# A change to a kernel

A Trainium2 kernel in raw Bass. Each change is traced through the code before it is run; then its result is given, and at the end why.

## The inputs

From the reference program:

~~~python
kernel_name = 'mk_seq_preln_d1_jaxref_r4_b359d8'
~~~

The reference program's inputs, by name, type and shape:

~~~text
L0_attn_x: float32 [16, 512, 256]
L0_attn_W_attn: float32 [256, 768]
L0_attn_b_attn: float32 [768]
L0_attn_W_proj: float32 [256, 256]
L0_attn_b_proj: float32 [256]
L0_ffn_ln_scale: float32 [256]
L0_ffn_ln_bias: float32 [256]
L0_ffn_gate_w: float32 [8, 256]
L0_ffn_Wg: float32 [8, 256, 512]
L0_ffn_Wu: float32 [8, 256, 512]
L0_ffn_Wd: float32 [8, 512, 256]
L0_ffn_sWg: float32 [256, 512]
L0_ffn_sWu: float32 [256, 512]
L0_ffn_sWd: float32 [512, 256]
~~~

## The kernel

This version passes the check below. Parts that the changes do not touch are left out, as marked.

~~~python
from contextlib import ExitStack
import numpy as np
import concourse.bass as bass
from concourse import mybir
F32 = mybir.dt.float32
F32R = mybir.dt.float32r
F16 = mybir.dt.float16
BF16 = mybir.dt.bfloat16
I32 = mybir.dt.int32
ALU = mybir.AluOpType
ACT = mybir.ActivationFunctionType
AX_X = mybir.AxisListType.X
RMAX = bass.bass_isa.ReduceOp.max
P = 128
BEFORE_MAX = 38
EPS = 1e-5
# ... lines 17 to 22 stand in the diff
        self.sem, self.base, self.n = sem, 0, 0
    def link(self, engine, instruction):
        instruction.then_inc(self.sem, 1)
        self.n += 1
        engine.wait_ge(self.sem, self.base + self.n)
def some(value):
    return not isinstance(value, int) or value > 0
def build(nc, x, w_attn, b_attn, w_proj, b_proj, ln_scale, ln_bias, gate_w, Wg, Wu, Wd, sWg, sWu, sWd, rope, out):
    NTOK, C = x.shape
    T = 512
    NB = NTOK // T
    NT = T // P
    H = 16
    HD = C // H
    GH = 4
    NG = H // GH
    UN = 10
    LOADS = 18 * 16
    E = Wg.shape[0]
    HID = Wg.shape[2]
    TILES = NTOK // P
    BLOCKS = (2 * NTOK + E * (P - 1)) // P
    BLOCKS += BLOCKS % 2
    CC, HC = C // P, HID // P
    WG, WU, WD = 0, 2 * CC * HID, 4 * CC * HID
    SLOT = 4 * CC * HID + 2 * HC * C
    def scratch(name, shape, dt):
        return nc.dram_tensor(name, shape, dt, kind="Internal").ap()
    x1_d = scratch("x1_d", (NTOK, C), F32)
    xhl_d = scratch("xhl_d", (NTOK + P, 2 * C), F16)
    tok_d = scratch("tok_d", (P * BLOCKS, 2), I32)
    xv = x.rearrange("(b t p) c -> b p t c", t=NT, p=P)
    x1v = x1_d.rearrange("(b j t p) c -> b j p t c", j=2, t=2, p=P)
    xhlv = xhl_d[0:NTOK].rearrange("(b j t p) c -> b j p t c", j=2, t=2, p=P)
    with ExitStack() as ctx:
        def sb(name, shape, dt):
            return ctx.enter_context(nc.sbuf_tensor(name, shape, dt))
        ctx_a = ctx.enter_context(ExitStack())
        def sb_a(name, shape, dt):
            return ctx_a.enter_context(nc.sbuf_tensor(name, shape, dt))
        def sem(name):
            return ctx.enter_context(nc.semaphore(name))
        bank = [ctx.enter_context(nc.psum_tensor(f"bank{i}", [P, 512], F32)) for i in range(8)]
        ps_s, ps_t, ps_o, ps_q, ps_m, ps_y = bank[0:2], bank[2:4], bank[4], bank[5], bank[6], bank[7]
        ident_h = sb("ident_h", [P, P], F16)
        wsh = sb("wsh", [P, SLOT], F16)
# ... lines 69 to 76 stand in the diff
        inv = sb("inv", [P, 3, 4], F32)
        wsc = sb("wsc", [P, 3, 4], F32)
        run3 = sb("run3", [P, 3], F32)
        silu_s = sb("silu_s", [P, 2], F32)
        h_s = sb("h_s", [P, 2], F32)
        y_s = sb("y_s", [P, 2], F32)
        lg_s = sb("lg_s", [P, 1], F32)
        gate_t = sb("gate_t", [P, CC, E], F32)
        gs_t = sb("gs_t", [P, 2 * CC, E], F32)
        gate_hl = sb("gate_hl", [P, 2, CC, E], F16)
        lns = sb("lns", [P, 2, CC], F32)
        ones_f = sb("ones_f", [P, P], F32)
        sgb = sb("sgb", [P, 2, E], F32)
        cs = sb_a("cs", [P, 2, 256], F32)
        bvb = sb_a("bvb", [P, C], F32)
        bpb = sb_a("bpb", [P, C], F32)
        wa = early[:, 0:9 * C].rearrange("p (k n) -> p k n", k=3)
        shared_raw = early[:, 0:SLOT // 2]
        wah = sb_a("wah", [P, 2, 3 * C], F32R)
        wal = sb_a("wal", [P, 2, 3 * C], F32R)
        wp = sb_a("wp", [P, 2, C], F32)
        bcol = sb_a("bcol", [P, 4], F32)
        qk_max = sb_a("qk_max", [P, 2], F32)
        qk_top = sb_a("qk_top", [P, 2], F32)
        qk_inv = sb_a("qk_inv", [P, 2], F32)
        qk_scale = sb_a("qk_scale", [P, 2], F32)
        exp_scale = sb_a("exp_scale", [P, 1], F32)
        rope_t = early[:, 9 * C:15 * C].rearrange("p (a k n) -> p a k n", a=2, k=3)
        x_in = sb_a("x_in", [P, 2, NT, C], F32)
        xn = sb_a("xn", [P, NT, C], F32)
        st6 = sb_a("st6", [P, NT, 6], F32)
        mv = sb_a("mv", [P, NT, 2], F32)
        rstd = sb_a("rstd", [P, NT], F32)
        shift = sb_a("shift", [P, NT], F32)
        xh = sb_a("xh", [P, 2, T], F32R)
        xl = sb_a("xl", [P, 2, T], F32R)
        qkh = sb_a("qkh", [P, 4, T], F16)
        qkl = sb_a("qkl", [P, 4, T], F16)
        q_op = sb_a("q_op", [P, H // 2, T], F16)
        k_op = sb_a("k_op", [P, H, T], F16)
        v_op = sb_a("v_op", [P, 2, NT, H, 32], F32)
        mx = sb_a("mx", [P, 2, NT, GH], F32)
        prob = sb_a("prob", [P, 2, UN, 512], F32)
        o_t = sb_a("o_t", [P, 2, NG, T], F32)
        rec = sb_a("rec", [P, 2, H], F32)
        y = sb_a("y", [P, 2, C], F32)
        y_t = sb_a("y_t", [P, 2, 2, P], F32)
        xres = sb_a("xres", [P, NT, C], F32)
        x1 = sb_a("x1", [P, 2, 2, C], F32)
        st6b = sb_a("st6b", [P, 2, 6], F32)
        mvb = sb_a("mvb", [P, 2, 2], F32)
# ... lines 128 to 133 stand in the diff
        xrow = sb("xrow", [P, 2, 2 * C], F16)
        xt = sb("xt", [P, 2, 2 * CC, P], F16)
        sg = sb("sg", [P, 2, HID], F32)
        hb = sb("hb", [P, HID], F32)
        hth = sb("hth", [P, HC, P], F16)
        htl = sb("htl", [P, HC, P], F16)
        ysb = sb("ysb", [P, 2, C], F32)
        x1t = sb("x1t", [P, 2, C], F32)
        spare = wbuf[:, (E - 1) * SLOT:]
        lrow = spare[:, 0:4 * 4 * 2 * C].rearrange("p (a t n) -> p a t n", a=4, t=4)
        xtl = spare[:, 4 * 4 * 2 * C:4 * 4 * 2 * C + 2 * 2 * 2 * CC * P].rearrange(
            "p (a t c n) -> p a t c n", a=2, t=2, c=2 * CC)
        zero_h = sb("zero_h", [P, 2 * C], F16)
        ones_b = sb("ones_b", [P, P], BF16)
        before_b = sb("before_b", [P, P], BF16)
        rvar = sb("rvar", [P, 2, TILES], F32)
        rhalf = sb("rhalf", [P, TILES], F32)
        lg = sb("lg", [P, TILES, E], F32)
        lg2 = sb("lg2", [P, TILES, E], F32)
        tmp = sb("tmp", [P, TILES, E], F32)
        oh = sb("oh", [P, 2, TILES, E], F32)
        sel = sb("sel", [P, TILES, E], BF16)
        m12 = sb("m12", [P, 4, TILES], F32)
        rw = sb("rw", [P, 6, TILES], F32)
        iota_e = sb("iota_e", [P, E], F32)
        iota_j = sb("iota_j", [P, TILES], F32)
        iota_b = sb("iota_b", [1, BLOCKS], F32)
# ... lines 161 to 164 left out
        slot_i = sb("slot_i", [P, 2, TILES], I32)
        row_i = sb("row_i", [P, 3, 2, TILES], I32)
        dest_i = sb("dest_i", [P, TILES, 2], I32)
        tok_w = sb("tok_w", [P, TILES, 2, 2], I32)
        tok_rows = sb("tok_rows", [P, BLOCKS, 2], I32)
        no_tok = sb("no_tok", [P, BLOCKS, 2], I32)
# ... lines 171 to 173 left out
        blk_off = sb("blk_off", [1, BLOCKS], I32)
        to_col = sb("to_col", [P, 2, 2], I32)
        tw_col = sb("tw_col", [P, 2, 4], I32)
        ga_col = sb("ga_col", [P, 2, 1], I32)
        ad_col = sb("ad_col", [P, 2, 1], I32)
# ... lines 179 to 182 left out
        names = ("k_zeroed const_in w_in x_in0 x_in1 res_in ops0 ops1 ops2 ops3 "
                 "pool_const attn_w qk_topped biascols scales_done "
                 "xn_done shift_done xnT_in xh_done xl_done qk_in qkh_done qkl_done v_in v_done "
                 "s_in max_done m_in m_done t_in exp_done sel_done pv_in o_done "
# ... lines 187 to 195 left out
                 "weights_done pool_passed sp_passed dve_passed").split()
        S = {n: sem(n) for n in names}
# ... lines 198 to 224 left out
        def batches(engine, body, link=None, links=0):
# ... lines 226 to 230 left out
            with engine.Fori(0, LOOPS) as i:
                if link:
                    link.base = i * links
                body(2 * i + 3, 1, **full)
                body(2 * i + 4, 0, **full)
            if link:
                assert link.n - before == links, link.n - before
                link.base, link.n = 0, before + LOOPS * links
# ... lines 239 to 256 left out
        def shared_blocks(engine, body, beside=None, first=None, second=None, middle=None, link=None, links=0):
# ... lines 258 to 267 left out
            with engine.Fori(0, E // 2) as i:
                if link:
                    link.base = i * links
# ... lines 271 to 274 left out
            if link:
                assert link.n - before == links, link.n - before
                link.base, link.n = 0, before + E // 2 * links
# ... lines 278 to 302 left out
        def power_scale(dve, link, r):
            link.link(dve, nc.vector.tensor_scalar(top[:, r], top[:, r], 1e-9, None, ALU.max))
            link.link(dve, nc.vector.tensor_scalar(top[:, r].bitcast(I32), top[:, r].bitcast(I32), 0x7F800000,
                                                   None, ALU.bitwise_and))
            link.link(dve, nc.vector.reciprocal(inv[:, r], top[:, r]))
            link.link(dve, nc.vector.tensor_scalar(wsc[:, r], inv[:, r], 2.0 ** 14, None, ALU.mult))
        def scale_columns(dve, link, r):
            power_scale(dve, link, r)
            nc.vector.tensor_scalar(silu_s[:, r:r + 1], top[:, r, 0:1], 2.0 ** -25, None, ALU.mult)
            nc.vector.tensor_scalar(h_s[:, r:r + 1], inv[:, r, 0:1], 2.0 ** -28, None, ALU.mult)
            link.link(dve, nc.vector.scalar_tensor_tensor(out=y_s[:, r:r + 1], in0=top[:, r, 0:1],
                                                          scalar=2.0 ** -11, in1=top[:, r, 1:2],
                                                          op0=ALU.mult, op1=ALU.mult))
            link.link(dve, nc.vector.tensor_tensor(y_s[:, r:r + 1], y_s[:, r:r + 1], top[:, r, 2:3], ALU.mult))
# ... lines 317 to 320 left out
        def _(sp):
            def load_x(b, par):
                sp.dma_start(x_in[:, par], xv[b]).then_inc(x_loaded[par], 16)
            def load_group(n, g):
                j = g // 2
                sp.wait_ge(S["qkl_done"], 4 * n + 2 * j + 2)
                sp.sem_inc(S["sp_passed"], 1)
                if some(4 * UN * n + UN * (g + 1) - 4 * UN):
                    sp.wait_ge(S["t_in"], 4 * UN * n + UN * (g + 1) - 4 * UN)
                    sp.sem_inc(S["sp_passed"], 1)
                r0 = 64 * (g % 2)
                for quad, (qs, ks) in enumerate(((qkh, qkh), (qkh, qkl), (qkl, qkh))):
                    for t in range(2):
                        sp.dma_start(q_op[32 * quad:32 * quad + 32, 2 * g + t, :],
                                     qs[r0 + 32 * t:r0 + 32 * t + 32, 2 * j, :]).then_inc(ops_in[g], 16)
                    for h in range(GH):
                        row = 32 * quad + HD * (h % 2)
                        sp.dma_start(k_op[row:row + HD, GH * g + h, :],
# ... lines 339 to 341 left out
            sp.dma_start(wa[0:1, 2, :], b_attn.unsqueeze(0)).then_inc(S["w_in"], 16)
            sp.dma_start(cs[:], rope.unsqueeze(0).broadcast_to([P, 2, 256])).then_inc(S["w_in"], 16)
            load_x(0, 0)
            load_x(1, 1)
            sp.dma_start(bvb[:], b_attn[2 * C:].unsqueeze(0).broadcast_to([P, C])).then_inc(S["const_in"], 16)
            sp.dma_start(bpb[:], b_proj.unsqueeze(0).broadcast_to([P, C])).then_inc(S["const_in"], 16)
# ... lines 348 to 355 left out
            for k, (src, n) in enumerate(((sWg, HID), (sWu, HID), (sWd, C))):
                sp.dma_start(shared_raw[:, k * CC * HID:(k + 1) * CC * HID].rearrange("p (c n) -> p c n", n=n),
                             src.rearrange("(c p) n -> p c n", p=P)).then_inc(S["shw_in"], 16)
            def store_half(b, j):
                sp.wait_ge(S["lo_done"], 2 * b + j + 1)
                sp.sem_inc(S["sp_passed"], 1)
# ... lines 362 to 364 left out
            def body(b, par, cur, prev, prev2, nxt, nxt2):
                if nxt2:
                    sp.wait_ge(S["xn_done"], b + 1)
                    sp.sem_inc(S["sp_passed"], 1)
                    load_x(b + 2, par)
                if prev:
                    if some(2 * (b - 1)):
                        sp.wait_ge(S["x1_done"], 2 * (b - 1))
                        sp.sem_inc(S["sp_passed"], 1)
# ... lines 374 to 391 left out
            def rows(n, par):
                if some(n - 1):
                    sp.wait_ge(S["xT_in"], n - 1)
                    sp.sem_inc(S["sp_passed"], 1)
                sp.dma_start(xrow[:, par], xhl_d[bass.ds(n * P, P), :]).then_inc(row_loaded[par], 16)
            def residual_rows(n, par):
                if some(n - 1):
                    sp.wait_ge(S["y_out"], n - 1)
                    sp.sem_inc(S["sp_passed"], 1)
                sp.dma_start(x1t[:, par], x1_d[bass.ds(n * P, P), :]).then_inc(x1_loaded[par], 16)
            def logit_rows(q, buf):
                if some(2 * q - 6):
                    sp.wait_ge(S["lxT_in"], 2 * q - 6)
                    sp.sem_inc(S["sp_passed"], 1)
# ... lines 406 to 419 left out
            def body(n, par, half, prev, with_logits):
# ... lines 421 to 424 left out
                if prev:
                    sp.wait_ge(S["y_out"], n)
                    sp.sem_inc(S["sp_passed"], 1)
# ... lines 428 to 431 left out
            def load_matrix(e, k):
                if some(48 * e + 16 * k):
                    sp.wait_ge(S["w_exp"], 48 * e + 16 * k)
                    sp.sem_inc(S["sp_passed"], 1)
                (off, n), src = MATS[k], (Wg, Wu, Wd)[k]
                dst = wraw[:, bass.ds(e + 1, 1), off // 2:off // 2 + n]
                w = src[bass.ds(e, 1)].rearrange("o (c p) n -> p (o c) n", p=P)
                sp.dma_start(dst.rearrange("p o (c n) -> p (o c) n", n=w.shape[2]), w).then_inc(S["w_exp"], 16)
# ... lines 440 to 449 left out
                for k in range(6):
                    body(6 * i + (ROUTE_END + k), k % 2, 0, True, False)
                    load_matrix(2 * i + (E // 2 + k // 3), k % 3)
            with sp.Fori(E // 4, E // 2) as i:
                for k in range(6):
                    body(6 * i + (ROUTE_END + k), k % 2, 0, True, False)
            for n in range(MAX_END, SPLIT_AT):
                body(n, n % 2, 0, True, False)
            with sp.Fori(0, E // 2 - 1) as i:
                for k in range(4):
                    body(4 * i + (SPLIT_AT + k), k % 2, 0, True, False)
            for n in range(TILES - 4, TILES):
                if n == TILES - 1:
                    sp.wait_ge(scattered[0], 16 * TILES)
                    sp.wait_ge(scattered[1], 16 * TILES)
                    sp.dma_start(tok_rows[:].rearrange("p n o -> p (n o)"), tok_d.rearrange("(p n) o -> p (n o)", p=P)
                                 ).then_inc(S["rows_in"], 16)
                body(n, n % 2, 0, True, False)
            n = TILES - 1
            sp.wait_ge(S["y_out"], n + 1)
            sp.dma_start(out[n * P:(n + 1) * P, :], ysb[:, n % 2]).then_inc(y_stored[n % 2], 16)
        @block.gpsimd
        def _(pool):
            link = Count(S["pool_link"])
            nc.gpsimd.memset(wa[:, 2, :], 0.0).then_inc(S["pool_const"], 1)
            link.link(pool, nc.gpsimd.memset(ident[:], 0.0))
# ... lines 476 to 488 stand in the diff
            pool.wait_ge(S["pool_const"], 4)
            k_sel = k_op[96:128].rearrange("p (g h) n -> p g h n", h=GH)
            nc.gpsimd.affine_select(out=k_sel, in_=k_sel, compare_op=ALU.not_equal, fill=-SHIFT_UNIT, base=0,
                                    pattern=[[0, NG], [-1, GH], [0, T]],
                                    channel_multiplier=1).then_inc(S["pool_const"], 1)
            pool.wait_ge(S["pool_const"], 5)
            def input_rstd(n):
                pool.wait_ge(S["var_done"], n + 1)
                pool.sem_inc(S["pool_passed"], 1)
                nc.gpsimd.tensor_tensor(rstd[:], mv[:, :, 1], neghalf[:], ALU.pow).then_inc(S["rstd_done"], 1)
            input_rstd(0)
            pool.wait_ge(S["attn_w"], 1)
            nc.gpsimd.partition_all_reduce(qk_top[:], qk_max[:], P, RMAX).then_inc(S["qk_topped"], 1)
            input_rstd(1)
            def residual_rstd(bp, j):
                pool.wait_ge(S["varb_done"], 2 * bp + j + 1)
                pool.sem_inc(S["pool_passed"], 1)
                nc.gpsimd.tensor_tensor(rstdb[:], mvb[:, :, 1], neghalf[:, 0:2],
                                        ALU.pow).then_inc(S["rstdb_done"], 1)
            def select(G, u, half):
                pool.wait_ge(S["exp_done"], UN * G + u + 1)
                pool.sem_inc(S["pool_passed"], 1)
                bankv = prob[:, half, u, :]
                if u < 4:
                    v, pat = bankv[:, 0:P], [[1, P]]
                elif u < 8:
# ... lines 515 to 517 left out
                nc.gpsimd.affine_select(out=v, in_=v, compare_op=ALU.is_ge, fill=0.0, base=0, pattern=pat,
                                        channel_multiplier=-1).then_inc(S["sel_done"], 1)
            def body(b, par, cur, prev, prev2, nxt, nxt2):
                for g in range(NG):
# ... lines 522 to 524 left out
                    for s in range(UN):
# ... lines 526 to 529 left out
                        if prev:
                            for t in range(NT):
                                if (g, s) == X_BIAS[t]:
                                    if t == 0:
                                        pool.wait_ge(S["const_in"], 48)
                                        pool.wait_ge(S["res_in"], 16 * b)
                                        pool.sem_inc(S["pool_passed"], 1)
                                    last = nc.gpsimd.tensor_tensor(xres[:, t], xres[:, t], bpb[:], ALU.add)
# ... lines 538 to 545 left out
                        if not cur and (g, s) == PREP_TOP:
                            pool.wait_ge(S["gprep"], 1)
                            nc.gpsimd.partition_all_reduce(top[:, 1:3, :], top[:, 1:3, :], P, RMAX
# ... lines 549 to 558 left out
            nc.gpsimd.iota(no_tok[:, :, 0], [[0, BLOCKS]], base=NTOK, channel_multiplier=1).then_inc(S["bconst"], 1)
            nc.gpsimd.memset(ones_b[:], 1.0)
            nc.gpsimd.memset(zeros[:], 0.0)
            nc.gpsimd.iota(iota_e[:], [[1, E]], base=0, channel_multiplier=0, allow_small_or_imprecise_dtypes=True)
            nc.gpsimd.iota(iota_j[:], [[P, TILES]], base=0, channel_multiplier=0,
                           allow_small_or_imprecise_dtypes=True)
            for k in range(2):
                nc.gpsimd.iota(tok_w[:, :, k, 0], [[P, TILES]], base=0, channel_multiplier=1)
            link.link(pool, nc.gpsimd.memset(before_b[:], 1.0))
            link.link(pool, nc.gpsimd.affine_select(out=before_b[:], in_=before_b[:], compare_op=ALU.is_gt,
                                                    fill=0.0, base=0, pattern=[[1, P]], channel_multiplier=-1))
            nc.gpsimd.iota(iota_b[:], [[1, BLOCKS]], base=0, channel_multiplier=0,
# ... lines 571 to 577 left out
            def scatter(t, par, i):
                if some(32 * i):
                    pool.wait_ge(scattered[par], 32 * i)
                    pool.sem_inc(S["pool_passed"], 1)
# ... lines 582 to 585 left out
                pool.sem_inc(S["pool_passed"], 1)
# ... lines 587 to 596 left out
            nc.gpsimd.partition_all_reduce(top[:, 0, 0:3], run3[:], P, RMAX).then_inc(S["topped"], 1)
# ... lines 598 to 602 left out
            def gather(n, par):
                pool.wait_ge(S["xT_in"], n - 1)
                pool.sem_inc(S["pool_passed"], 1)
# ... lines 606 to 608 left out
                pool.sem_inc(S["pool_passed"], 1)
# ... lines 610 to 613 left out
            def add(n, par):
# ... lines 615 to 617 left out
                pool.sem_inc(S["pool_passed"], 1)
                if some(n - N_SH):
                    pool.wait_ge(S["y_added"], 16 * (n - N_SH))
                    pool.sem_inc(S["pool_passed"], 1)
                pool.wait_ge(S["y_out"], n + 1)
                pool.sem_inc(S["pool_passed"], 1)
                pool.indirect_dma_start(
                    out=out, out_offset=bass.IndirectOffsetOnAxis(ap=ad_col[:, par, :], axis=0),
                    in_=ysb[:, par], in_offset=None, compute_op=ALU.add).then_inc(S["y_added"], 16)
# ... lines 627 to 630 left out
            for n in range(N_SH, N_SH + 2):
                gather(n + 4, n % 2)
                add(n, n % 2)
            with pool.Fori(0, BLOCKS // 2 - 3) as i:
                for par in range(2):
                    gather(2 * i + (N_SH + 6 + par), par)
                    add(2 * i + (N_SH + 2 + par), par)
            for n in range(N_ALL - 4, N_ALL):
                add(n, n % 2)
            pool.wait_ge(S["y_added"], 16 * BLOCKS)
        @block.scalar
        def _(act):
            def normalise(n, par, t):
                if t == 0:
                    act.wait_ge(S["shift_done"], n + 1)
                    if some(2 * n):
                        act.wait_ge(S["xnT_in"], 2 * n)
                last = nc.scalar.activation(xn[:, t], x_in[:, par, t], ACT.Identity, bias=shift[:, t:t + 1],
                                            scale=rstd[:, t:t + 1])
                if t == NT - 1:
                    last.then_inc(S["xn_done"], 1)
            def xn_high(n, c, src=ps_q):
                act.wait_ge(S["xnT_in"], 2 * n + c + 1)
                if some(4 * n):
                    act.wait_ge(S["qk_in"], 4 * n)
                nc.scalar.copy(xh[:, c, :], src[:]).then_inc(S["xh_done"], 1)
            def qk_high(n, i, src=ps_q):
                act.wait_ge(S["qk_in"], 4 * n + i + 1)
                for g in (0, 1) if i < 2 else (2, 3):
                    if some(LOADS * n):
                        act.wait_ge(ops_in[g], LOADS * n)
                nc.scalar.activation(qkh[:, i, :], src[:], ACT.Identity,
                                     bias=bcol[:, i:i + 1]).then_inc(S["qkh_done"], 1)
            def prologue():
                act.wait_ge(S["pool_const"], 4)
                for t in range(NT):
                    normalise(0, 0, t)
                for c in range(2):
                    xn_high(0, c, XN_BANK[c])
                act.wait_ge(S["scales_done"], 1)
                for i in range(4):
                    qk_high(0, i, QK_BANK[i])
# ... lines 673 to 684 stand in the diff
                    act.wait_ge(xhl_stored[j], 16 * bp)
                nc.scalar.activation(xhl[:, j, :, 0, :], xf[:], ACT.Copy, scale=X_SCALE
                                     ).then_inc(S["hi_done"], 1)
            def body(b, par, cur, prev, prev2, nxt, nxt2):
                for g in range(NG):
                    G = 4 * b + g
                    has1 = (cur or g < 1) and (prev or g >= 1)
                    has2 = (cur or g < 2) and (prev or g >= 2)
                    for s in range(UN):
                        if s == M_ROWS and has1:
                            act.wait_ge(S["m_in"], G)
                            pair = 2 * ((g - 1) % 4)
                            nc.scalar.activation(
                                q_op[96:96 + GH, pair:pair + 2, :],
                                ps_m[0:GH, :].unsqueeze(1).broadcast_to([GH, 2, T]),
                                ACT.Copy, scale=1.0 / SHIFT_UNIT).then_inc(S["m_done"], 1)
                        if s >= LAG - UN and has1:
                            exponentials(G - 1, s + UN - LAG, (g - 1) % 2)
                        elif s < LAG - UN and has2:
                            exponentials(G - 2, s + 2 * UN - LAG, g % 2)
                        if s == O_OUT and has2:
                            opar = par if g >= 2 else 1 - par
                            nb = b if g >= 2 else b - 1
                            act.wait_ge(S["pv_in"], G - 1)
                            if some(4 * (nb - 1)):
                                act.wait_ge(S["ot_in"], 4 * (nb - 1))
                            nc.scalar.copy(o_t[:, opar, (g - 2) % 4, :], ps_o[:]).then_inc(S["o_done"], 1)
# ... lines 712 to 734 left out
                        if not cur and (g, s) in PREP_HIGH:
# ... lines 736 to 738 left out
                            nc.scalar.activation(wsh[:, off:off + n], shared_raw[:, off // 2:off // 2 + n], ACT.Copy,
                                                 scale=wsc[:, 1, m:m + 1]).then_inc(S["shsplit_done"], 1)
# ... lines 741 to 748 left out
            def silu(n, par, r):
# ... lines 750 to 752 left out
                nc.scalar.activation(sg[:, par], ps_g[:], ACT.Silu, scale=silu_s[:, r:r + 1]
# ... lines 754 to 766 left out
            def second(e, k):
                off, n = MATS[k]
                act.wait_ge(S["wlo_done"], 3 * e + 1)
                nc.scalar.activation(wbuf[:, bass.ds(e * SLOT + off, n)],
                                     wraw[:, bass.ds(e + 1, 1), off // 2:off // 2 + n],
                                     ACT.Copy, scale=wsc[:, 0, k:k + 1]).then_inc(S["whi_done"], 1)
# ... lines 773 to 782 left out
            def result(n, par):
# ... lines 784 to 786 left out
                nc.scalar.activation(ysb[:, par], ps_z[:, 0:C], ACT.Copy, scale=row_w[:, bass.ds(n - N_SH, 1)]
# ... lines 788 to 798 left out
        def _(dve):
# ... lines 800 to 809 left out
            def variance(n):
                dve.wait_ge(S["stats_taken"], n + 1)
                dve.sem_inc(S["dve_passed"], 1)
# ... lines 813 to 815 left out
                nc.vector.tensor_scalar(mv[:, :, 1], mv[:, :, 1], EPS, None,
                                        ALU.add).then_inc(S["var_done"], 1)
# ... lines 818 to 821 left out
            def xn_low(n, c, src=ps_q):
                dve.wait_ge(S["xh_done"], 2 * n + c + 1)
                nc.vector.tensor_tensor(xl[:, c, :], src[:], xh[:, c, :].bitcast(F32),
                                        ALU.subtract).then_inc(S["xl_done"], 1)
            def qk_low(n, i, src=ps_q):
                dve.wait_ge(S["qkh_done"], 4 * n + i + 1)
                nc.vector.scalar_tensor_tensor(out=qkl[:, i, :], in0=src[:], scalar=bcol[:, i:i + 1],
                                               in1=qkh[:, i, :], op0=ALU.add,
                                               op1=ALU.subtract).then_inc(S["qkl_done"], 1)
            def values(n, par, j, src=ps_q):
# ... lines 832 to 834 left out
                for t in range(2):
                    last = nc.vector.tensor_tensor(
                        v_op[:, par, 2 * j + t, :, 0:HD],
                        src[:, 256 * t:256 * t + 256].rearrange("p (h d) -> p h d", d=HD),
                        bvb[:].rearrange("p (h d) -> p h d", d=HD), ALU.add)
                last.then_inc(S["v_done"], 1)
            def prologue():
                nc.vector.memset(k_op[:], 0.0).then_inc(S["k_zeroed"], 1)
# ... lines 843 to 854 left out
                cosv = cs[:, 0:1, :].broadcast_to([P, 3, 256])
                sinv = cs[:, 1:2, :].broadcast_to([P, 3, 256])
# ... lines 857 to 861 left out
                link.link(dve, nc.vector.tensor_tensor(od, od, rope_t[:, 0], ALU.add))
# ... lines 863 to 868 left out
                link.link(dve, nc.vector.tensor_scalar(qk_top[:].bitcast(I32), qk_top[:].bitcast(I32),
                                                       0x7F800000, None, ALU.bitwise_and))
                link.link(dve, nc.vector.reciprocal(qk_inv[:], qk_top[:]))
                link.link(dve, nc.vector.tensor_scalar(qk_scale[:], qk_inv[:], 16.0, None, ALU.mult))
                nc.vector.scalar_tensor_tensor(out=exp_scale[:], in0=qk_top[:, 0:1], scalar=1.0 / 256,
                                               in1=qk_top[:, 1:2], op0=ALU.mult, op1=ALU.mult)
                for s in range(2):
                    w_s = wa[:, :, 256 * s:256 * s + 256]
                    last = nc.vector.tensor_scalar(w_s, w_s, qk_scale[:, s:s + 1], None, ALU.mult)
                last.then_inc(S["attn_w"], 1)
                dve.wait_ge(S["biascols"], 1)
                nc.vector.tensor_copy(bcol[:], ps_m[:, 0:4])
                link.link(dve, nc.vector.tensor_copy(wah[:], wa[:, 0:2, :]))
                nc.vector.tensor_tensor(wal[:], wa[:, 0:2, :], wah[:].bitcast(F32),
                                        ALU.subtract).then_inc(S["scales_done"], 1)
            def prologue_qkv():
                dve.wait_ge(S["const_in"], 48)
                for c in range(2):
                    xn_low(0, c, XN_BANK[c])
                for i in range(2):
                    qk_low(0, i, QK_BANK[i])
                for j in range(2):
                    values(0, 0, j, V_BANK[j])
                for i in range(2, 4):
                    qk_low(0, i, QK_BANK[i])
                stats(1, 1, 0)
                stats(1, 1, 1)
                variance(1)
                input_shift(1)
            prologue()
# ... lines 899 to 910 stand in the diff
                    top(0, 384, dst[:, 2, u - 4:u - 3])
# ... lines 912 to 919 stand in the diff
                dve.wait_ge(S["ot_in"], k + 1)
                ov = ps_y[:].rearrange("p (h d) -> p h d", d=32)
                link.link(dve, nc.vector.reciprocal(rec[:, q % 2], ov[:, :, HD]))
                if some(2 * bp + q // 2):
                    dve.wait_ge(S["yT_in"], 2 * bp + q // 2)
                nc.vector.tensor_tensor(y[:, q % 2].rearrange("p (h d) -> p h d", d=HD), ov[:, :, 0:HD],
                                        rec[:, q % 2].unsqueeze(2).broadcast_to([P, H, HD]),
                                        ALU.mult).then_inc(S["y_done"], 1)
            def residual(bp, j):
                k = 2 * bp + j
                dve.wait_ge(S["pr_in"], k + 1)
                dve.wait_ge(S["xb_done"], bp + 1)
                if some(16 * bp):
                    dve.wait_ge(x1_stored[j], 16 * bp)
                nc.vector.tensor_tensor(x1[:, j].rearrange("p t c -> p (t c)"), ps_m[:],
                                        xres[:, 2 * j:2 * j + 2].rearrange("p t c -> p (t c)"), ALU.add
                                        ).then_inc(S["x1_done"], 1)
            def residual_stats(bp, j):
                dve.wait_ge(S["x1_done"], 2 * bp + j + 1)
                for t in range(2):
                    last = nc.vector.bn_stats(st6b[:, t], x1[:, j, t])
                last.then_inc(S["x1_taken"], 1)
            def residual_variance(bp, j):
                dve.wait_ge(S["x1_taken"], 2 * bp + j + 1)
                dve.sem_inc(S["dve_passed"], 1)
                for t in range(2):
                    last = nc.vector.bn_aggr(mvb[:, t], st6b[:, t])
                link.link(dve, last)
                link.link(dve, nc.vector.tensor_copy(var_all[:, bass.ds(NT * bp + 2 * j, 2)], mvb[:, :, 1]))
                nc.vector.tensor_scalar(mvb[:, :, 1], mvb[:, :, 1], EPS, None,
                                        ALU.add).then_inc(S["varb_done"], 1)
# ... lines 951 to 965 left out
            def prepare_maxima():
                dve.wait_ge(S["shw_in"], 48)
                dve.wait_ge(S["misc_in"], 48)
                link.link(dve, nc.vector.memset(top[:], 0.0))
                nc.vector.memset(run3[:], 0.0)
                nc.vector.tensor_reduce(top[:, 1, 0:3], shared_raw.rearrange("p (m n) -> p m n", m=3), AX_X,
# ... lines 972 to 977 left out
                nc.vector.tensor_reduce(top[:, 2, 0:1], gs_t[:, 0:CC], mybir.AxisListType.XY, ALU.max,
                                        apply_absolute_value=True).then_inc(S["gprep"], 1)
            def prepare_scales():
# ... lines 981 to 983 left out
                nc.vector.tensor_scalar(lg_s[:], top[:, 2, 0:1], 2.0 ** -25, None, ALU.mult)
# ... lines 985 to 1053 left out
            def per_tile(v):
                return v.unsqueeze(2).broadcast_to([P, TILES, E])
            def per_expert(v):
                return v.unsqueeze(1).broadcast_to([P, TILES, E])
            def step(instruction):
                link.link(dve, instruction)
            def route_logits():
# ... lines 1061 to 1065 left out
                step(V.tensor_tensor(lg[:], lg[:], per_expert(sgb[:, 1]), ALU.add))
            def largest(k, src):
                step(V.tensor_reduce(m12[:, k], src[:], AX_X, ALU.max))
                step(V.tensor_tensor(tmp[:], src[:], per_tile(m12[:, k]), ALU.is_equal))
                step(V.scalar_tensor_tensor(out=tmp[:], in0=tmp[:], scalar=-float(E), in1=per_expert(iota_e[:]),
                                            op0=ALU.mult, op1=ALU.add))
            def one_hot(k):
                step(V.tensor_reduce(rw[:, 0], tmp[:], AX_X, ALU.min))
                step(V.tensor_scalar(rw[:, 0], rw[:, 0], float(E), None, ALU.add))
                step(V.tensor_tensor(oh[:, k], per_expert(iota_e[:]), per_tile(rw[:, 0]), ALU.is_equal))
                if k == 0:
                    step(V.scalar_tensor_tensor(out=lg2[:], in0=oh[:, 0], scalar=MASKED, in1=lg[:], op0=ALU.mult,
                                                op1=ALU.add))
            def choose():
                V.tensor_tensor(sel[:], oh[:, 0], oh[:, 1], ALU.add).then_inc(S["sel_ready"], 1)
                step(V.tensor_tensor(tmp[:], lg[:], per_tile(m12[:, 0]), ALU.subtract))
                V.tensor_tensor(m12[:, 2], m12[:, 1], m12[:, 0], ALU.subtract).then_inc(S["exp_in"], 1)
            def weigh():
                dve.wait_ge(S["exp_out"], 1)
                step(V.tensor_reduce(rw[:, 0], tmp[:], AX_X, ALU.add))
                step(V.reciprocal(rw[:, 1], rw[:, 0]))
                step(V.tensor_tensor(rw[:, 2], m12[:, 3], rw[:, 1], ALU.mult))
                step(V.scalar_tensor_tensor(out=rw[:, 3], in0=rw[:, 1], scalar=EPS, in1=rw[:, 2], op0=ALU.add,
                                            op1=ALU.add))
# ... lines 1090 to 1093 left out
            def count():
                dve.wait_ge(S["ranks_in"], 1)
                totals = ps_r[1][:].rearrange("p (t e) -> p e t", e=E)
                for e in range(E):
                    last = V.tensor_tensor_scan(out=incl[:, e], data0=totals[:, e], data1=zeros[:], initial=0.0,
                                                op0=ALU.add, op1=ALU.add)
                step(last)
            def count_blocks():
                cmp = lg2[:].rearrange("p t e -> p (t e)").rearrange("p (e t) -> p e t", e=E)
                step(V.tensor_tensor(cmp, incl[:, :, TILES - 1:TILES].broadcast_to([P, E, TILES]),
                                     iota_j[:].unsqueeze(1).broadcast_to([P, E, TILES]), ALU.is_gt))
                step(V.tensor_reduce(nblk[:, 0], cmp, AX_X, ALU.add))
                step(V.tensor_tensor_scan(out=nblk[:, 1], data0=nblk[:, 0], data1=zeros[:, 0:E], initial=0.0,
                                          op0=ALU.add, op1=ALU.add))
                step(V.tensor_tensor(nblk[:, 2], nblk[:, 1], nblk[:, 0], ALU.subtract))
                step(V.tensor_scalar(nblk[:, 3], nblk[:, 2], float(P), None, ALU.mult))
            def rows_in_order():
                step(V.tensor_tensor(lg[:], inclt, ps_r[1][:].rearrange("p (t e) -> p t e", e=E), ALU.subtract))
                step(V.tensor_tensor(lg[:], lg[:], ranks, ALU.add))
                step(V.tensor_tensor(lg[:], lg[:], per_expert(nblk[:, 3]), ALU.add))
            def place():
                for k in range(2):
                    step(V.tensor_tensor(lg2[:], oh[:, k], lg[:], ALU.mult))
                    step(V.tensor_reduce(slot_f[:, k], lg2[:], AX_X, ALU.add))
# ... lines 1118 to 1120 left out
                V.scalar_tensor_tensor(out=dest_i[:].rearrange("p t k -> p k t"), in0=row_i[:, 0],
                                       scalar=float(BLOCKS), in1=row_i[:, 1],
                                       op0=ALU.mult, op1=ALU.add).then_inc(S["slots_done"], 1)
            def experts_of_blocks():
                step(V.tensor_tensor(blk_cmp[:], iota_b[:].unsqueeze(2).broadcast_to([1, BLOCKS, E - 1]),
                                     nblk[0:1, 1, 0:E - 1].unsqueeze(1).broadcast_to([1, BLOCKS, E - 1]),
                                     ALU.is_ge))
                step(V.tensor_reduce(blk_f[:], blk_cmp[:], AX_X, ALU.add))
# ... lines 1129 to 1133 left out
            step(V.tensor_scalar(rvar[:, 0], var_all[:], EPS, None, ALU.add))
            step(V.reciprocal(rvar[:, 1], rvar[:, 0]))
            step(V.tensor_tensor(rvar[:, 0], rvar[:, 1], var_all[:], ALU.mult))
            V.tensor_scalar(rvar[:, 0], rvar[:, 0], EPS, None, ALU.add).then_inc(S["route_var"], 1)
# ... lines 1138 to 1161 left out
            def result(n, par, half):
# ... lines 1163 to 1166 left out
                nc.vector.scalar_tensor_tensor(out=ysb[:, par], in0=ps_z[:, 0:C], scalar=y_s[:, 1:2],
                                               in1=x1t[:, par], op0=ALU.mult, op1=ALU.add
# ... lines 1169 to 1181 left out
            def first(e, k):
                dve.wait_ge(S["w_exp"], 48 * e + 48)
                off, n = MATS[k]
                link.link(dve, nc.vector.tensor_reduce(
                    top[:, 0, k:k + 1], wraw[:, bass.ds(e + 1, 1), off // 2:off // 2 + n].rearrange(
                        "p o n -> p (o n)"), AX_X, ALU.max, apply_absolute_value=True))
                link.link(dve, nc.vector.tensor_tensor(run3[:, k:k + 1], run3[:, k:k + 1], top[:, 0, k:k + 1],
                                                       ALU.max))
                nc.vector.sem_inc(S["wmax_done"], 1)
# ... lines 1191 to 1224 left out
        def _(pe):
            def transpose_xn(n, c, out=None):
# ... lines 1227 to 1233 left out
                for t in range(NT):
                    last = nc.tensor.transpose(out[:, P * t:P * (t + 1)], xn[:, t, P * c:P * (c + 1)], ident[:])
# ... lines 1236 to 1263 left out
                for t in range(2):
                    tok = slice(P * (2 * j + t), P * (2 * j + t + 1))
                    last = products(out[:, 256 * t:256 * t + 256],
                                    [((xh[:, c, tok], xl[:, c, tok]),
                                      (wah[:, c, 2 * C:], wal[:, c, 2 * C:])) for c in range(2)])
                last.then_inc(S["v_in"], 1)
            def prologue():
                for c in range(2):
                    transpose_xn(0, c, XN_BANK[c])
                pe.wait_ge(S["attn_w"], 2)
                pe.wait_ge(S["pool_const"], 3)
                for i in range(4):
                    col = 256 * (i % 2) + P * (i // 2)
                    last = nc.tensor.matmul(ps_m[:, i:i + 1], wa[0:1, 2, col:col + P], one[0:1, :],
                                            start=True, stop=True)
                last.then_inc(S["biascols"], 1)
                pe.wait_ge(S["scales_done"], 1)
                for i in range(2):
                    project_qk(0, i, QK_BANK[i])
                for j in range(2):
                    project_v(0, j, V_BANK[j])
                for i in range(2, 4):
                    project_qk(0, i, QK_BANK[i])
            prologue()
            def scores(b, G, g, u):
                if u == 0:
                    pe.wait_ge(ops_in[g], LOADS * (b + 1))
# ... lines 1291 to 1314 stand in the diff
                    pe.wait_ge(S["m_done"], G - 1)
                if g == 0:
                    if some(2 * (b - 1)):
                        pe.wait_ge(S["x1_done"], 2 * (b - 1))
                if g == 3:
                    if some(2 * (b - 1) + 1):
                        pe.wait_ge(S["x1_done"], 2 * (b - 1) + 1)
                for q in range(NT):
                    last = nc.tensor.transpose(ps_m[0:GH, P * q:P * (q + 1)], mx[:, (g - 1) % 2, q, :], ident[:])
                last.then_inc(S["m_in"], 1)
            def shifted(G, gg, u):
                if u == 0:
                    pe.wait_ge(S["m_done"], G + 1)
                if some(UN * G + u - 1):
                    pe.wait_ge(S["exp_done"], UN * G + u - 1)
                out = ps_t[u % 2]
                def mm(h, k, lo, start, stop):
                    n = T - P * k
                    return nc.tensor.matmul(out[:, lo:lo + n], k_op[:, GH * gg + h, P * k:P * (k + 1)],
                                            q_op[:, 2 * gg + h // 2, P * k:], start=start, stop=stop)
                if u < 4:
                    last = mm(u, 0, 0, True, True)
                elif u < 8:
                    mm(u - 4, 1, 0, True, False)
                    last = mm(u - 4, 3, 384, False, True)
                else:
                    mm(2 * (u - 8), 2, 0, True, False)
                    last = mm(2 * (u - 8) + 1, 2, 256, False, True)
                last.then_inc(S["t_in"], 1)
            def mix(G, gg, vpar, nb, piece):
# ... lines 1345 to 1351 left out
                for h in range(GH):
                    unit, lo = ((h, 0), (4 + h, 0), (8 + h // 2, 256 * (h % 2)), (4 + h, 384))[k]
                    n = T - P * k
                    last = nc.tensor.matmul(ps_o[32 * h:32 * h + 32, P * k:], v_op[:, vpar, k, GH * gg + h, :],
                                            pr[:, unit, lo:lo + n], start=(piece == 0), stop=(piece == 3))
                if piece == 3:
                    last.then_inc(S["pv_in"], 1)
            def transpose_o(bp, opar, q):
# ... lines 1360 to 1368 left out
                for g in range(NG):
                    last = nc.tensor.transpose(ps_y[:, P * g:P * (g + 1)], o_t[:, opar, g, P * q:P * (q + 1)],
                                               ident[:])
                last.then_inc(S["ot_in"], 1)
            def transpose_y(bp, j):
                pe.wait_ge(S["y_done"], 4 * bp + 2 * j + 2)
                for t in range(2):
                    for c in range(2):
                        last = nc.tensor.transpose(ps_y[:, P * (2 * t + c):P * (2 * t + c + 1)],
                                                   y[:, t, P * c:P * (c + 1)], ident[:])
# ... lines 1379 to 1482 left out
            def transpose_hidden(n):
# ... lines 1484 to 1486 left out
                for k in range(HC):
                    last = nc.tensor.transpose(ps_h[:, P * k:P * (k + 1)], hb[:, P * k:P * (k + 1)], ident[:])
# ... lines 1489 to 1521 left out
            def beside(n):
                if n == RANKS_AT:
                    pe.wait_ge(S["sel_ready"], 1)
                    flat = sel[:].rearrange("p t e -> p (t e)")
# ... lines 1526 to 1533 left out
            offset = [pe.alloc_register("offset_even"), pe.alloc_register("offset_odd")]
            offset_down = pe.alloc_register("offset_down")
            def at(register):
                return pe.snap(register, min_val=0, max_val=(E - 1) * SLOT)
            def routed(n, par, half, prev, nxt):
# ... lines 1539 to 1545 left out
                if nxt:
                    pe.reg_load(offset[1 - par], blk_off[0:1, bass.ds(n - (N_SH - 1), 1)])
# ... lines 1548 to 1550 left out
            pe.reg_load(offset[0], blk_off[0:1, 0:1])
# ... lines 1552 to 1563 left out
def kernel(**inputs):
# ... lines 1565 to 1572 left out
    for name in ("in_L0_ffn_ln_scale", "in_L0_ffn_ln_bias"):
        arrays[name] = np.ascontiguousarray(arrays[name].reshape(-1, P).T)
# ... lines 1575 to 1582 left out
~~~

## The check

Each version is built for the chip and then run in the instruction-level simulator with its race detector on. The run must end, and the outputs must be finite and agree with the reference within bounds. A version can fail by a data race, a semaphore race, a deadlock, NaN or inf, wrong values, a read of memory that it has not written, or a refusal by the build. The simulator fills memory that was never written with NaN and refuses most reads of bytes that still belong to an earlier tile.

## Change 1, to the kernel above

~~~diff
--- before.py
+++ after.py
@@ -17,6 +17,7 @@
 X_SCALE = 2048.0
 SHIFT_UNIT = 32768.0
 MASKED = -1e30
+LEAST = -3e38
 DVE_LINKS = 18
 class Count:
     def __init__(self, sem):
@@ -69,8 +70,6 @@
         var_all = sb("var_all", [P, TILES], F32)
         early = sb("early", [P, SLOT // 2 + 3 * 256], F32)
         ident = sb("ident", [P, P], F32)
-        ident_b = sb("ident_b", [P, P], BF16)
-        mask = sb("mask", [P, P], BF16)
         one = sb("one", [P, 1], F32)
         neghalf = sb("neghalf", [P, 4], F32)
         top = sb("top", [P, 3, 4], F32)
@@ -128,6 +127,8 @@
         rstdb = sb_a("rstdb", [P, 2], F32)
         xf = sb_a("xf", [P, 2, C], F32)
         xhl = sb_a("xhl", [P, 2, 2, 2, C], F16)
+        causal = sb_a("causal", [P, T], F32)
+        masked_s = sb_a("masked_s", [P, T], BF16)
         ctx_a.close()
         wbuf = sb("wbuf", [P, (E + 1) * SLOT], F16)
         wraw = wbuf[:].bitcast(F32).rearrange("p (s n) -> p s n", s=E + 1)
@@ -476,13 +477,13 @@
             link.link(pool, nc.gpsimd.affine_select(
                 out=ident[:], in_=ident[:], compare_op=ALU.not_equal, fill=1.0, base=0,
                 pattern=[[-1, P]], channel_multiplier=1))
-            nc.gpsimd.tensor_copy(ident_b[:], ident[:])
             nc.gpsimd.tensor_copy(ident_h[:], ident[:])
             nc.gpsimd.memset(one[:], 1.0)
             nc.gpsimd.memset(ones_f[:], 1.0)
             nc.gpsimd.memset(neghalf[:], -0.5).then_inc(S["pool_const"], 1)
-            link.link(pool, nc.gpsimd.memset(mask[:], 0.0))
-            nc.gpsimd.affine_select(out=mask[:], in_=mask[:], compare_op=ALU.is_ge, fill=MASKED, base=0,
+            link.link(pool, nc.gpsimd.memset(causal[:], 0.0))
+            diagonal = causal[:, T - P:]
+            nc.gpsimd.affine_select(out=diagonal, in_=diagonal, compare_op=ALU.is_ge, fill=MASKED, base=0,
                                     pattern=[[-1, P]], channel_multiplier=1).then_inc(S["pool_const"], 1)
             nc.gpsimd.memset(q_op[:], 0.0).then_inc(S["pool_const"], 1)
             pool.wait_ge(S["k_zeroed"], 1)
@@ -673,12 +674,14 @@
                 for t in range(NT):
                     normalise(1, 1, t)
             prologue()
+            exp_by = act.alloc_register("exp_by")
+            act.reg_load(exp_by, exp_scale[0:1, 0:1])
             def exponentials(G, u, half):
                 if u == 0 and some(G - 1):
                     act.wait_ge(S["pv_in"], G - 1)
                 act.wait_ge(S["t_in"], UN * G + u + 1)
                 nc.scalar.activation(prob[:, half, u, :], ps_t[u % 2][:], ACT.Exp,
-                                     scale=exp_scale[:]).then_inc(S["exp_done"], 1)
+                                     scale=exp_by).then_inc(S["exp_done"], 1)
             def residual_high(bp, j):
                 act.wait_ge(S["xf_done"], 2 * bp + j + 1)
                 if some(16 * bp):
@@ -899,12 +902,16 @@
             prologue_qkv()
             def row_max(G, g, u):
                 dve.wait_ge(S["s_in"], UN * G + u + 1)
+                dve.sem_inc(S["dve_passed"], 1)
                 if u == 0:
                     if some(G - 1):
                         dve.wait_ge(S["m_in"], G - 1)
+                        dve.sem_inc(S["dve_passed"], 1)
                 src, dst = ps_s[u % 2], mx[:, g % 2]
                 def top(lo, n, out):
-                    return nc.vector.tensor_reduce(out, src[:, lo:lo + n], AX_X, ALU.max)
+                    return nc.vector.tensor_tensor_reduce(
+                        out=masked_s[:, lo:lo + n], in0=src[:, lo:lo + n], in1=causal[:, T - n:], scale=1.0,
+                        scalar=LEAST, op0=ALU.add, op1=ALU.max, accum_out=out)
                 if u < 4:
                     last = top(0, 512, dst[:, 3, u:u + 1])
                 elif u < 8:
@@ -912,8 +919,8 @@
                     last = top(384, 128, dst[:, 0, u - 4:u - 3])
                 else:
                     c = 2 * (u - 8)
-                    last = nc.vector.tensor_reduce(dst[:, 1, c:c + 2],
-                                                   src[:].rearrange("p (h n) -> p h n", h=2), AX_X, ALU.max)
+                    top(0, 256, dst[:, 1, c:c + 1])
+                    last = top(256, 256, dst[:, 1, c + 1:c + 2])
                 last.then_inc(S["max_done"], 1)
             def divide(bp, q):
                 k = 4 * bp + q
@@ -1291,24 +1298,19 @@
                 if some(UN * G + u - 1):
                     pe.wait_ge(S["max_done"], UN * G + u - 1)
                 out = ps_s[u % 2]
-                def mm(h, q, lo, start):
-                    nc.tensor.matmul(out[:, lo:lo + P * (q + 1)],
-                                     q_op[0:96, 2 * g + h // 2, P * q:P * (q + 1)],
-                                     k_op[0:96, GH * g + h, 0:P * (q + 1)], start=start, stop=False)
-                cols = out[:].rearrange("p (s n) -> p s n", n=P)
+                def mm(h, q, lo, start, stop):
+                    return nc.tensor.matmul(out[:, lo:lo + P * (q + 1)],
+                                            q_op[0:96, 2 * g + h // 2, P * q:P * (q + 1)],
+                                            k_op[0:96, GH * g + h, 0:P * (q + 1)], start=start, stop=stop)
                 if u < 4:
-                    mm(u, 3, 0, True)
-                    sel, n = cols[:, 3:4, :], 1
+                    last = mm(u, 3, 0, True, True)
                 elif u < 8:
-                    mm(u - 4, 2, 0, True)
-                    mm(u - 4, 0, 384, False)
-                    sel, n = cols[:, 2:4, :], 2
+                    mm(u - 4, 2, 0, True, False)
+                    last = mm(u - 4, 0, 384, False, True)
                 else:
-                    mm(2 * (u - 8), 1, 0, True)
-                    mm(2 * (u - 8) + 1, 1, 256, False)
-                    sel, n = cols[:, 1:4:2, :], 2
-                nc.tensor.matmul(sel, ident_b[:], mask[:].unsqueeze(1).broadcast_to([P, n, P]),
-                                 start=False, stop=True).then_inc(S["s_in"], 1)
+                    mm(2 * (u - 8), 1, 0, True, False)
+                    last = mm(2 * (u - 8) + 1, 1, 256, False, True)
+                last.then_inc(S["s_in"], 1)
             def maxima(b, G, g):
                 pe.wait_ge(S["max_done"], UN * G)
                 if some(G - 1):
~~~

### Trace

**1. The hunks in order.**
- `LEAST = -3e38` is added.
- `ident_b` and `mask` (256 bytes each per partition) go.
- `causal` F32 (2048 bytes) and `masked_s` BF16 (1024 bytes) are appended at the end of the `sb_a` scope.
- Pool: the `ident_b` copy goes. `causal` is zeroed, and its last 128 columns get the triangular fill. The increments of `pool_const` stay where they were.
- ACT: `exp_by` is loaded from `exp_scale[0:1, 0:1]` and becomes the scale of `exponentials`.
- DVE `row_max`: one or two `dve_passed` increments are added. `tensor_reduce` becomes `tensor_tensor_reduce` with `causal` added and output `masked_s`. The last case is split into two calls.
- PE `scores`: the mask matmul goes. `s_in` moves to the last score matmul, and the stop flags change.

**2. Space and aliasing.** C is 256 (HD 16) and HID is 512, since 15C = 3840 equals SLOT/2 + 768 with SLOT 6144. The large members of the attention scope are `prob` 40960, `k_op`, `v_op` and `o_t` 16384 each, `x_in` and `q_op` 8192 each, and `wah`/`wal` 12288. With the rest the scope comes to about 164400 bytes, or about 167500 after the change. The lasting tensors before it (`wsh` 12288, `early` 15360, small ones) add about 30000. The total is near 197500 of about 212992, more than 5 KiB clear. Both new tensors come last, so every earlier attention buffer keeps its offset relative to `wbuf`. Do later-phase buffers reach offset 164400 while attention runs? With E = 8, `wbuf` takes 110592, the token buffers about 18000, and the routing tensors about 25000 even at 64 tiles. The sum stays near 154000, although a few declarations are left out. No printed tensor falls on the new pair.

**3. Who writes `causal` before DVE reads it?** Pool does `link.link(pool, nc.gpsimd.memset(causal[:], 0.0))`, which waits for the memset, and then the `affine_select` with the second `pool_const` increment. `q_op` gives the third. Pool waits for `k_zeroed` and later for 4. DVE has no direct wait on `pool_const`. PE's prologue has `pe.wait_ge(S["pool_const"], 3)`, and all increments come from Pool, one each, so 3 includes the fill. The first `s_in` increment is issued after that wait, and `row_max` starts with `dve.wait_ge(S["s_in"], UN * G + u + 1)`. For G=0, u=0 that needs 1, so the chain is Pool, PE, DVE. `causal` is never rewritten in attention.

**4. Mask geometry.** The fill keeps 0 where partition − column ≥ 0 and writes −1e30 elsewhere. `causal[:, T - n:]` ends in the triangle.
- u=0: n=512, query tile 3, diagonal at 384..511.
- u=4: n=384, query tile 2, diagonal at 256..383. Then n=128 for query tile 0, all triangle.
- u=8: two slices of 256 for heads 0 and 1, query tile 1, triangle over 128..255 of each. u=9 gives c=2 and columns 2, 3.

The old mask matmul hit the same column blocks: 3, then 2 and 3, then 1 and 3. Scale 1.0 changes nothing, and −3e38 lies below every sum. −1e30 is finite in BF16. The output shapes `[P,1]` match the slices of `mx`.

**5. Operands of the DVE instruction.** in0 is PSUM and in1 is SBUF, so only one tensor input is in PSUM, which the Trainium skill's PSUM page requires of VectorE. The output is in SBUF, so the 4-byte PSUM write rule is not involved. The accumulator goes to F32 `mx`. The BF16 tensor is never consumed, and the reduction is a maximum rather than a sum. A rounded maximum would in any case only move a shift that softmax cancels. All start partitions are 0.

**6. Overwriting `masked_s`.** Units u−1 and u both write it. PE waits for `max_done` of UN*G+u−1, which proves only unit u−2, so no semaphore orders the write of u−1 before that of u. Can they swap? Both are on DVE. The skill's VectorE page says the next op does not start until the pipe empties, and warns that this is no fence for a read after a write. No instruction reads `masked_s`, so only write after write remains, on one strict FIFO. The passing code relies on in-order DVE completion, as with `exp_scale`, which has no increment of its own. It does link `memset(top)` before a reduce into `top`, so how the detector treats this pair stays a residual doubt.

**7. `max_done` and `mx`.** For u ≥ 4 the first call has no increment and the second does. PE's `maxima` waits for UN*G, and the next write of the same half of `mx` waits for `m_in` G−1. Both are unchanged. The new `sem_inc`s follow their waits on DVE, and no printed line waits on `dve_passed`. They add at most 11 to it per group, like the existing unit counters in size.

**8. PE flags.** u=4: `mm(0, 2, 0, True, False)` clears the bank's bits, then `mm(0, 0, 384, False, True)` meets clear bits on columns 384..511 and overwrites. Columns 0..383 are a finished product. `shifted` uses the same start/stop pattern with ACT reading the result, so the group convention works there. For u<4 one matmul starts and stops. PE matmuls complete in order, so `s_in` on the last covers both. No matmul reads the removed tensors in the printed lines.

**9. Does removing the mask leak future keys?** `shifted` and `exponentials` never used it. Pool's `select` still zeroes the triangle of `prob`. The row maximum still excludes masked keys, so exponents at allowed keys keep their shift.

**10. The register scale.** DVE writes `exp_scale` before `attn_w` and `scales_done`. ACT's prologue has `act.wait_ge(S["scales_done"], 1)` before `qk_high`, and the load follows it. `exp_scale` comes from `qk_top`, which `partition_all_reduce` makes equal on all partitions, so partition 0 stands for all. Nothing printed rewrites `exp_scale` or `exp_by`. Is a register holding F32 bits legal as scale? The ScalarE page names immediates and pointer operands; the Trainium skill does not say how a register fills that field. A raw 32-bit load into an fp32 immediate field would be right, whereas an integer reading would break the values. No printed line shows such a fault.

**11. Forecast.** No certain fault appears. The riskiest new read is `causal` on DVE, closed by `pe.wait_ge(S["pool_const"], 3)` through `s_in`. Two doubts remain: the untracked overwrite of `masked_s`, and the register as scale. The version is expected to pass.

Verdict before the run: it passes the check (chance of passing: 70 in 100).

### Result

The version was refused by the build.

~~~text
AssertionError: regs_load/values_load source must be int, got in_.dtype = float32. HW TENSOR_LOAD bitcasts raw bytes into an untyped register; a float source would be bit-reinterpreted as int and is almost certainly a bug — tensor_copy to an int tile first.
  line 1582, in kernel: build(nc, *args, out)
  line 642, in build: @block.scalar
  line 678, in _: act.reg_load(exp_by, exp_scale[0:1, 0:1])
~~~

## Trying a fix

The message says that a register load needs an integer source and that `in_.dtype` is float32, because the load copies raw bytes into an untyped register. It names `act.reg_load(exp_by, exp_scale[0:1, 0:1])`, a line that change 1 added. `exp_scale` is declared with dtype F32, so the build stops there, before any instruction runs. Step 10 asked how the scale field reads the register, but not what the load accepts. The other printed loads read `blk_off`, which is I32. The repair has to supply an integer view with the same 32 bits, since the register stands for an fp32 scale. The message's suggested `tensor_copy` to an integer tile would convert the value and lose a fractional scale. `bitcast(I32)`, which `power_scale` already uses, states the raw-bit reading openly.

~~~diff
--- before.py
+++ after.py
@@ -676,5 +676,5 @@
             prologue()
             exp_by = act.alloc_register("exp_by")
-            act.reg_load(exp_by, exp_scale[0:1, 0:1])
+            act.reg_load(exp_by, exp_scale[0:1, 0:1].bitcast(I32))
             def exponentials(G, u, half):
                 if u == 0 and some(G - 1):
~~~

The source becomes I32 over the same four bytes, so the refusal goes; shape, space and every semaphore count stay. The load still follows the `scales_done` wait in the prologue of ACT. The build stopped early, so later faults may be hidden: `scale=exp_by` may be refused or read as an integer, and the repeated write of `masked_s` by DVE without a link may be reported. The first is the larger risk. Chance of passing: 72 in 100.

The patched version failed with a data race.

~~~text
RaceCondition: Single-core race (core 0)
WRITE(masked_s) without proper synchronization with prior op WRITE(masked_s) which is DVE instruction #54, but this WRITE is only synchronized with DVE instructions through #53.
Prior Instruction I-5683 : DVE TENSOR_TENSOR_REDUCE_ADD_MAX out=[dt.bfloat16@masked_s_set:[[512, 128], [1, 512]], dt.float32@mx_set+12:[[32, 128], [1, 1]]] in=[dt.float32@bank0_set:[[512, 128], [1, 512]], dt.float32@causal_set:[[512, 128], [1, 512]], -300000000000000000000000000000000000000, 1] isa_opcode=174 verify=True op_name=TENSOR_TENSOR_REDUCE_ADD_MAX rd1_en=True subdim=0 shape=CustomDveShape.TTSS imm2=0.0 row=1 perf_max=0 stateful=False 
[cut]
~~~

### A second try, on top of the first

The first fault is gone: the build accepts the load, and a second fault that it hid now shows. The message is cut after the prior instruction, which writes all 512 columns of `masked_s` from `bank0` into `mx` at offset 12, as unit 0 of group 0 does (3 * 4 + 0). The write reported is likely unit 1's. Its `s_in` chain carries no completion of unit 0: for unit u, PE waits for `max_done` of UN*G+u-1, so it proves units up to u-2. Step 6 counted this, then leaned on the order of the DVE queue. Change 1 gave every unit one `masked_s`. A DVE wait for unit u-1, or a separate buffer for it, would repair this. Two halves by `u % 2` fit the existing chain and add no wait.

~~~diff
--- before.py
+++ after.py
@@ -129,5 +129,5 @@
         xhl = sb_a("xhl", [P, 2, 2, 2, C], F16)
         causal = sb_a("causal", [P, T], F32)
-        masked_s = sb_a("masked_s", [P, T], BF16)
+        masked_s = sb_a("masked_s", [P, 2, T], BF16)
         ctx_a.close()
         wbuf = sb("wbuf", [P, (E + 1) * SLOT], F16)
@@ -911,5 +911,5 @@
                 def top(lo, n, out):
                     return nc.vector.tensor_tensor_reduce(
-                        out=masked_s[:, lo:lo + n], in0=src[:, lo:lo + n], in1=causal[:, T - n:], scale=1.0,
+                        out=masked_s[:, u % 2, lo:lo + n], in0=src[:, lo:lo + n], in1=causal[:, T - n:], scale=1.0,
                         scalar=LEAST, op0=ALU.add, op1=ALU.max, accum_out=out)
                 if u < 4:
~~~

Unit u now overwrites unit u-2, whose `max_done` PE has waited for before the matmuls behind `s_in` of u. At a group's start, unit 0 meets unit 8 of the group before, within UN*G-1. The two calls of one unit write disjoint columns. Space grows by 1024 bytes per partition, against more than 5 KiB clear by step 2. The main risk left is how `scale=exp_by` is read when the values are compared, though the build now takes it. Chance of passing: 85 in 100.

The patched version passed the check.

The run confirms that the integer view is accepted and that values, with `scale=exp_by` in use, stay within bounds; the patched version was not run on a chip. The patch cures both faults for the check: the load's type, and the overwrite of `masked_s`, which the existing `max_done` to `s_in` chain now orders. The bitcast only declares the same four bytes as integer, and nothing reads `masked_s`, so neither edit changes a value that the kernel uses. It gives up 1024 bytes per partition, and no wait is added. No printed line shows another place to mend.

## Why change 1 failed

Two rules decide the case, both taken from the messages. A register load takes an integer source, so raw fp32 bits have to be declared as integer; before the change no printed line loaded a float into a register. The race detector wants one DVE write ordered before the next DVE write of the same bytes by a completion that the second has waited for, even if nothing reads them. The old `tensor_reduce` wrote only `mx`, so no such scratch existed.

On a chip. The build refuses this version, so no program exists and nothing reaches a chip.

The trace in hindsight. Step 10 asked "Is a register holding F32 bits legal as scale?", so the consumer was examined while the load's own source rule was assumed. It closed with "No printed line shows such a fault", although the printed load of `blk_off`, an I32 tensor, stands in contrast to the F32 `exp_scale` and should have prompted a check of the dtype rule.

Step 6 counted the semaphores rightly but left the result as "a residual doubt"; the second run shows that it was a fault for the check. Its precedent does not carry over: `exp_scale` is covered for a reader on another engine by a later DVE increment that the reader waits for, while the `s_in` wait between two writes of `masked_s` by neighbouring units does not carry the completion of the first.

Step 2 uses E = 8, which the listed shape of `L0_ffn_Wg`, [8, 256, 512], gives.

Step 3 miscounts `pool_const`. The memset of `wa[:, 2, :]` gives the first increment and the memset of `neghalf` the second, so the `affine_select` on `diagonal` gives the third and the memset of `q_op` the fourth. Its conclusion holds, since PE waits for 3.

Step 11 says "No certain fault appears", but the float source of the load was a certain refusal by the build.

To carry over. When a change moves a float value into an engine register, check the dtype of the load's source as well as the instruction that uses the register; raw fp32 bits need an explicit integer bitcast here. When it adds a DVE scratch output that nothing reads, count the completions between two writes of it all the same: the order of the DVE queue does not satisfy the race detector.
